# A change to a kernel

A Trainium2 kernel in raw Bass for eight cores. Each change is traced through the code before it is run; then its result is given, and at the end why.

## The inputs

From the reference program:

~~~python
kernel_name = 'mk_adaln_d1_jaxref_r8_4d2b70'
~~~

The reference program's inputs, by name, type and shape, before any split over the cores:

~~~text
L0_attn_x: float32 [8, 512, 128]
L0_attn_Wqkv: float32 [384, 128]
L0_attn_Wg: float32 [16, 128]
L0_attn_bg: float32 [16]
L0_attn_Wb: float32 [16, 128]
L0_attn_bb: float32 [16]
L0_attn_Wout: float32 [128, 128]
L0_ffn_norm1_w: float32 [128]
L0_ffn_norm2_w: float32 [128]
L0_ffn_wq: float32 [128, 128]
L0_ffn_wk: float32 [128, 128]
L0_ffn_wv: float32 [128, 128]
L0_ffn_wo: float32 [128, 128]
L0_ffn_router_w: float32 [128, 8]
L0_ffn_sh_gate: float32 [128, 256]
L0_ffn_sh_up: float32 [128, 256]
L0_ffn_sh_down: float32 [256, 128]
L0_ffn_e_gate: float32 [8, 128, 256]
L0_ffn_e_up: float32 [8, 128, 256]
L0_ffn_e_down: float32 [8, 256, 128]
L0_c: float32 [8, 128]
L0_wmod: float32 [128, 768]
~~~

## The kernel

This version passes the check below. Parts that the changes do not touch are left out, as marked.

~~~python
from contextlib import ExitStack
import concourse.bass as bass
from concourse import mybir
F32 = mybir.dt.float32
BF16 = mybir.dt.bfloat16
F32R = mybir.dt.float32r
ALU = mybir.AluOpType
ACT = mybir.ActivationFunctionType
AX = mybir.AxisListType.X
AXY = mybir.AxisListType.XY
P = 128
def adaln_block(nc, x, c, wmod, w_in, w_out, biases, w_attn, w_rout, norms, w_experts, out):
    T, D = x.shape
    H = (w_in.shape[1] - 3 * D) // 2
    DH = D // H
    NT = T // P
    E = w_rout.shape[1]
    FF = w_experts.shape[2] // 3
    NF = FF // P
    NE = E + 1
    LN_EPS, RMS_EPS, L2_EPS = 1e-5, 1e-6, 1e-12
    SCALE = float(DH) ** -0.5
    assert D == P and NT * P == T
    NSEG = P // H
    L = T // NSEG
    C = DH
    N = L // C
    R = 2 * DH
    HALF = N // 2
    PAIRED = 3
    PAIRED0 = 2
    WARM_START = 10
    WARM_H = 4
    WARM_TRANSFERS = 7
    WARM_SCORES = 1
    WARM_NORM = 4
    RHS_AT = 2
    NO = 4
    QPART = (0, 0, 0, 1, 1, 2)
    KPART = (0, 1, 2, 0, 1, 0)
    ROWS = DH * len(QPART)
    MROWS = 3
    NP = H // 2
    HT, TPH = T // 2, NT // 2
    NU = 2 * TPH
    PLACED = 2
    GP = 3
    GC = DH + 1
    NM = NE * NF
    LAG = 10
    NA = 8
    NGU = 4
    FIRST_WEIGHED = (3, 5)
    WPARTS = 2
    rows_dram = nc.dram_tensor("score_rows", [2, NP - PLACED, 2, DH, len(QPART), T], BF16, kind="Internal").ap()
    comb_dram = nc.dram_tensor("combine_rows", [2, TPH * E, P], F32, kind="Internal").ap()
    top = ExitStack()
    with top:
        def sem(name):
            return top.enter_context(nc.semaphore(name))
        def sb(name, shape, dt=F32, stack=top):
            return stack.enter_context(nc.sbuf_tensor(name, shape, dt))
        psum = top.enter_context(nc.psum_tensor("psum", [P, 8, 512], F32))
        def bank(i):
            return psum[:, i, :]
        x_tok = sb("x_tok", [P, NT, D])
        rows = sb("rows", [P, 4, D])
        ident = sb("ident", [P, P])
# ... lines 69 to 89 left out
        gb_col = sb("gb_col", [P, 1])
# ... lines 91 to 160 left out
        with ExitStack() as gdn:
            def gb(name, shape, dt=F32):
                return sb(name, shape, dt, gdn)
# ... lines 164 to 172 left out
            PPS = sum(N * (C - j) * R for j in range(C))
# ... lines 174 to 201 left out
            TB = C * HALF * R * DH
# ... lines 203 to 207 left out
            SS, SD = (NSEG - 1) * DH * DH, (NSEG - 1) * D
# ... lines 209 to 223 left out
        def fb(name, shape, dt=F32):
            return sb(name, shape, dt, ffn)
# ... lines 226 to 237 left out
        rest = fb("rest", [P, 2, T])
        negm = fb("negm", [P, 2, TPH, 2])
        mrest = fb("mrest", [P, 2, 2, TPH, 2])
        NX = 4
        mrows = fb("mrows", [P, 2, HT], BF16)
        ex = fb("ex", [P, NX, 2, 2 * HT])
        cb_first = fb("cb_first", [P, E, TPH, P])
        after = ex[:, :, :, :].rearrange("p b k t -> p (b k t)")
        SL = max(NGU * HT, 2 * 2 * HT)
        sl = after[:, 0:NGU * HT].rearrange("p (b t) -> p b t", t=HT)
        cb = (cb_first, after[:, SL:SL + E * HT].rearrange("p (e t n) -> p e t n", e=E, n=P))
        hid = ks[:, :, :, :].rearrange("p g j t -> p (g j t)").bitcast(F32).rearrange("p (b t) -> p b t", t=HT)
        NH = hid.shape[1]
        ct = fb("ct", [P, 2, HT])
        rc = fb("rc", [P, TPH, 2 * GP])
        ctx = fb("ctx", [P, NT, D])
        ctxT = fb("ctxT", [P, T])
        x3 = fb("x3", [P, NT, D])
        h2T = fb("h2T", [P, T])
        rt = fb("rt", [P, 5, TPH, E])
        r1 = fb("r1", [P, 8, TPH])
        comb = fb("comb", [P, TPH, E])
        combT = fb("combT", [TPH * E, P])
        h2_hi = fb("h2_hi", [P, T], F32R)
        h2_lo = fb("h2_lo", [P, T], F32R)
        act_hi = fb("act_hi", [P, NA, HT], F32R)
        act_lo = fb("act_lo", [P, NA, HT], F32R)
        dT = fb("dT", [P, T])
        s_ao = sem("attention1_out")
# ... lines 267 to 286 left out
        s_ring = sem("ring_units")
# ... lines 288 to 296 left out
        s_pv = sem("weighted_values")
# ... lines 298 to 303 left out
        s_lgm = sem("logits_less_max")
        s_lge = sem("logits_exp")
        s_dd = sem("top_two_difference")
        s_de = sem("top_two_exp")
        s_cm = sem("combine_weights")
        s_cmT = sem("combT_out")
        s_cst = sem("combine_stored")
        s_cld = [[sem(f"combine_spread{h}_{i}") for i in range(4)] for h in range(2)]
        s_gu = sem("gate_and_up_products")
        s_sl = sem("silu")
        s_whi = sem("expert_weights_high")
        s_wlo = sem("expert_weights_low")
        s_h2hi = sem("h2_high")
        s_h2lo = sem("h2_low")
        s_prod = sem("silu_times_up")
        s_wtd = sem("expert_hidden_weighted")
# ... lines 320 to 322 left out
        s_dn = sem("expert_down")
        s_dT = sem("dT_out")
        s_fin = sem("block_out")
        s_st = sem("stored")
        s_normw = sem("norm_weights_scaled")
        NWA, NWF = 3, 3
        turns = [(h, p) for h in range(2) for p in range(NP)]
        NW = len(turns)
# ... lines 331 to 337 left out
        TAIL = (("context_rows", 1, 3), ("output_projection", 6, 4), ("residual", 6, 4), ("rms", 7, 6),
# ... lines 339 to 343 left out
        LAST_SLOT = max(at for _, at, _ in TAIL)
        FIRST_TAIL = (NP + 2) * NU + 4
        def tail_at(h, slot):
            return [(kind, h, 0) for kind, *at in TAIL if at[h] == slot]
        def attention_window(w):
            steps = []
            for i in range(NU):
                steps += tail_at(0, w * NU + i - FIRST_TAIL)
                if w + 1 < PLACED and i in (0, 2):
                    steps.append(("place_q" if i == 0 else "place_k", w + 1, 0))
                if i % 2 == 0 and 0 <= w - 3 < NW:
                    steps.append(("values", w - 3, i // 2))
                    if i == 2 and w - 3 == groups[group_of[w - 3]][-1]:
                        steps.append(("weighted", group_of[w - 3], 0))
                if i % 2 == 1 and 0 <= w - 2 < NW:
                    steps.append(("shifted", w - 2, i // 2))
                if i == 2 and 0 <= w - 1 < NW:
                    steps += [("split", w - 1, 0), ("maxima", w - 1, 0)]
                    if w >= 2 and w - 2 < WPARTS * NE:
                        steps.append(("weights_low", (w - 2) // WPARTS, (w - 2) % WPARTS))
                    steps.append(("beside", w - 1, 0))
                if i == 3 and 0 <= w - 3 < NW and w - 3 == groups[group_of[w - 3]][-1]:
                    steps.append(("context", group_of[w - 3], 0))
                if i == 2 and w % WPARTS == 1 and w // WPARTS < NE:
                    steps.append(("weights_high", w // WPARTS, 0))
                if w < NW:
                    steps.append(("scores", w, i))
            return steps
        def expert_steps():
            last = NW - 1
            steps = [("values", last, 0)]
            for slot in range((NW + 2) * NU - FIRST_TAIL, LAST_SLOT + 1):
                steps += tail_at(0, slot)
            steps += [("gate_up", 0, 0), ("values", last, 1), ("weighted", len(groups) - 1, 0), ("silu", 0, 0), ("gate_up", 1, 0), ("silu", 1, 0)]
            weighed = hidden = 0
            for u in range(2 * NM + LAG):
                if 2 <= u < 2 * NM:
                    steps += [("gate_up", u, 0), ("silu", u, 0)]
                if u == 2:
                    steps.append(("context", len(groups) - 1, 0))
                steps += tail_at(1, u)
                for h in range(2):
                    late = u - h * NM - FIRST_WEIGHED[h] + 1
                    limit = min(h * NM + NF + max(2 * late, 0), (h + 1) * NM, u)
                    while h * NM <= weighed < limit:
                        if weighed % NM >= NF:
                            steps.append(("weigh", weighed, 0))
                        weighed += 1
                while hidden < min(u - 1, max(weighed - (u < 2 * NM), NF)):
                    steps.append(("hidden", hidden, 0))
                    hidden += 1
                if u >= LAG:
                    steps.append(("down", u - LAG, 0))
                if u - LAG == NM + 1:
                    steps.append(("down_out", 0, 0))
                if u - LAG == NM + 9:
                    steps.append(("block_out", 0, 0))
            return steps + [("down_out", 1, 0), ("block_out", 1, 0)]
        order = [("place_q", 0, 0), ("place_k", 0, 0)]
        for w in range(NW + 2):
            order += attention_window(w)
        left = [step for e in range(NE) for step in [("weights_high", e, 0)] + [("weights_low", e, i) for i in range(WPARTS)] if step not in order]
        order += left
        order += expert_steps()
        readers = {"place_q": (s_rel_act, "place_q"), "place_k": (s_rel_act, "place_k"), "maxima": (s_rel_act, "maxima"),
                   "scores": (s_rel_dve, "scores"), "context": (s_rel_dve, "context"),
                   "context_rows": (s_rel_act, "context_rows"), "output_projection": (s_rel_dve, "residual"),
                   "h2_rows": (s_rel_act, "h2_rows"), "logits": (s_rel_dve, "best_logit"),
                   "combine_rows": (s_rel_dve, "combine_out"), "block_out": (s_rel_dve, "block_out")}
        second_down = ("down", NM, 0)
        ring = [u for u in order if u[0] in readers or u == second_down]
        place_of = {u: i for i, u in enumerate(ring)}
        def released(u):
            reader, kind = readers[u[0]]
            until = order.index((kind, u[1], u[2])) + 1
            kinds = [k for r, k in readers.values() if r is reader]
            return reader, sum(1 + (s[0] == "place_k" and s[1] > 0) for s in order[:until] if s[0] in kinds)
        def ring_bank(u):
            return bank(place_of[u] % 3)
        def tiles(h):
            return range(h * TPH, (h + 1) * TPH)
        def half_of(h):
            return slice(h * HT, (h + 1) * HT)
        block = top.enter_context(nc.Block())
        @block.sync
        def _(sp):
            sp.dma_start(x_tok[:, :, :], x.rearrange("(t p) d -> p t d", p=P)).then_inc(s_x, 16)
            sp.dma_start(w_in_sb[:, :], w_in).then_inc(s_w, 16)
            sp.dma_start(bias_sb[:, :], biases).then_inc(s_w, 16)
            sp.dma_start(w_out_sb[:, :], w_out).then_inc(s_w, 16)
            sp.dma_start(w_attn_sb[:, :, :], w_attn).then_inc(s_wf, 16)
            sp.dma_start(w_rout_sb[:, :], w_rout).then_inc(s_wf, 16)
            sp.dma_start(norm_w[:, :], norms).then_inc(s_wf, 16)
            sp.wait_ge(s_oT, 1)
            for e in range(2):
                sp.dma_start(w_raw[:, e, :], w_experts[:, e, :]).then_inc(s_we[e], 16)
            def store(i, first, n, part, broadcast, ready, value):
                sp.wait_ge(ready, value)
                src = parts[PLACED * 2 * DH:P, i, part:part + 1, :] if broadcast else parts[PLACED * 2 * DH:P, i, part:part + n, :]
                if broadcast and n > 1:
                    src = src.broadcast_to([P - PLACED * 2 * DH, n, T])
                dst = rows_dram[i].rearrange("p g d r t -> (p g d) r t")
                sp.dma_start(dst[:, first:first + n, :], src).then_inc(s_stored[i], 16)
            store(0, 0, 3, 0, True, s_p1, 1)
            store(1, 5, 1, 0, True, s_p1, 2)
            store(0, 3, 2, 1, True, s_p2, 1)
            store(1, 3, 2, 0, False, s_p2, 2)
            store(0, 5, 1, 2, True, s_p3[0], 1)
            store(1, 0, 3, 0, False, s_p3[1], 1)
            sp.wait_ge(s_rows_set, 1)
            for i in range(2):
                sp.wait_ge(s_stored[i], 16 * 3)
                for g in range(2):
                    dst = (ks[:, g] if i else qs)[64 * g:64 * g + ROWS, PLACED:NP, :]
                    sp.dma_start(dst, rows_dram[i, :, g].rearrange("p d r t -> (d r) p t")).then_inc(s_spread[i], 16)
            for e in range(2, NE):
                sp.wait_ge(s_wlo, WPARTS * (e - 1))
                sp.dma_start(w_raw[:, e % 2, :], w_experts[:, e, :]).then_inc(s_we[e % 2], 16)
            for h in range(2):
                sp.wait_ge(s_cmT, h + 1)
                sp.dma_start(comb_dram[h], combT[:, :]).then_inc(s_cst, 16)
                sp.wait_ge(s_cst, 16 * (h + 1))
                if h:
                    sp.wait_ge(s_pv, 2 * NW)
                spread = comb_dram[h].rearrange("(t e) n -> e t n", e=E)
                per = E // 4
                for e in range(E):
                    sp.dma_start(cb[h][:, e], spread[e].partition_broadcast(P)).then_inc(s_cld[h][e // per], 16)
            for tt in range(NT):
                sp.wait_ge(s_fin, tt + 1)
                sp.dma_start(out[tt * P:(tt + 1) * P, :], x_tok[:, tt, :]).then_inc(s_st, 16)
            sp.wait_ge(s_st, 16 * NT)
            sp.wait_ge(s_cst, 32)
        @block.gpsimd
        def _(pool):
            done = [0]
            def link(ins):
                done[0] += 1
                ins.then_inc(s_pch, 1)
                pool.wait_ge(s_pch, done[0])
# ... lines 484 to 493 left out
            pool.wait_ge(s_const, 4 + E)
            def root(s_from, value, src, small, dst, s_to):
                n = dst.shape[1]
                pool.wait_ge(s_from, value)
                link(pool.tensor_tensor(above[:, 0:n], src, eps_wide[:, small, 0:n], ALU.add))
                pool.tensor_tensor(dst, above[:, 0:n], minus_half[:, 0:n], ALU.pow).then_inc(s_to, 1)
# ... lines 500 to 544 left out
            for i in range(PAIRED):
                pool.wait_ge(s_tb, C + 2 * i + 2)
                pool.tensor_tensor(tb[:, 1, 2 * i], tb[:, 1, 2 * i], tb[:, 1, 2 * i + 1], ALU.add).then_inc(s_tb_pairs, 1)
            link(pool.memset(v_ext[:, :, :, :], 0.0))
            for j in range(GP):
# ... lines 550 to 552 left out
            for n in range(1, N - 1):
# ... lines 554 to 557 left out
                pool.tensor_tensor(oprod[:, n % NO], py[:, n, :, DH:R].unsqueeze(2).broadcast_to([P, C, R, DH]),
                                   sh[:, n].unsqueeze(1).broadcast_to([P, C, R, DH]), ALU.mult).then_inc(s_op, 1)
            pool.wait_ge(s_pps, 2)
            link(pool.memset(qs[:, PLACED:NP, :], 0.0))
            for g in range(2):
                own, other = slice(64 * g, 64 * (g + 1)), slice(64 * (1 - g), 64 * (2 - g))
                link(pool.memset(ks[own, g, PLACED:NP, :], 1.0))
                link(pool.memset(ks[other, g, :, :], 0.0))
            pool.sem_inc(s_rows_set, 1)
            root(s_var2, NT, mv[:, :, 1], 0, rstd[:, :], s_rstd2)
            root(s_rms, NT, sums[:, :], 1, rstd_f[:, :], s_rmss)
            def split_maxima(w):
                pool.wait_ge(*released(("scores", w, NU - 1)))
                if w >= 2:
                    pool.wait_ge(s_ring, place_of[("maxima", w - 2, 0)] + 1)
                hi, mid, lo = (mpad[:, w % 2].rearrange("p t (g c) -> p t g c", g=2)[:, :, :, ROWS + i] for i in range(MROWS))
                m, a, b = negm[:, w % 2], mrest[:, w % 2, 0], mrest[:, w % 2, 1]
                link(pool.tensor_copy(hi, m))
                link(pool.tensor_tensor(a, m, hi, ALU.subtract))
                link(pool.tensor_copy(mid, a))
                pool.tensor_tensor(lo, a, mid, ALU.subtract).then_inc(s_mpart, 1)
            def maxima_beside(w):
                h, p = turns[w]
                pool.wait_ge(*released(("maxima", w, 0)))
                if p >= PLACED:
                    pool.wait_ge(s_spread[0], 32)
                pool.tensor_tensor(qs[:, p, half_of(h)], mrows[:, w % 2, :], qs[:, p, half_of(h)], ALU.add).then_inc(s_beside, 1)
            def weights_low(e, i):
                pool.wait_ge(s_whi, e + 1)
                piece = slice(i * 3 * FF // WPARTS, (i + 1) * 3 * FF // WPARTS)
                pool.tensor_tensor(w_lo[:, e, piece], w_raw[:, e % 2, piece], w_hi[:, e, piece], ALU.subtract).then_inc(s_wlo, 1)
            def hidden_low(u):
                pool.wait_ge(s_ahi, u + 1)
                pool.tensor_tensor(act_lo[:, u % NA, :], hid[:, u % NH, :], act_hi[:, u % NA, :], ALU.subtract).then_inc(s_alo, 1)
            for kind, a, b in order:
                if kind == "split":
# ... lines 594 to 612 left out
        def _(act):
# ... lines 614 to 660 left out
            def by_token_out(turn, g):
                act.wait_ge(s_t1, turn + 1)
                dst = tok16[:, g // 2, :, :, 4 * (g % 2):4 * (g % 2) + 4].rearrange("t s h r -> t r (s h)")
                act.activation(dst, psum[0:L, g, :].rearrange("t (r c) -> t r c", r=4), ACT.Copy).then_inc(s_tok, 1)
# ... lines 665 to 690 left out
            def placed_q(p):
                u = ("place_q", p, 0)
                act.wait_ge(s_ring, place_of[u] + 1)
                act.activation(qs[:, p, :], ring_bank(u), ACT.Copy).then_inc(s_rel_act, 1)
            def placed_k(p):
                u = ("place_k", p, 0)
                act.wait_ge(s_ring, place_of[u] + 1)
                for g in range(1 if p == 0 else 2):
                    own = slice(64 * g, 64 * (g + 1))
                    act.activation(ks[own, g, p, :], ring_bank(u)[own], ACT.Identity, bias=ones_rows[own, 0:1]).then_inc(s_rel_act, 1)
            def maxima_out(w):
                u = ("maxima", w, 0)
                act.wait_ge(s_ring, place_of[u] + 1)
                if w >= 2:
                    act.wait_ge(s_beside, w - 1)
                act.activation(mrows[:, w % 2, :], ring_bank(u)[:, 0:HT], ACT.Copy).then_inc(s_rel_act, 1)
            def exponentials(n):
                act.wait_ge(s_x2, n + 1)
                if n >= NX:
                    act.wait_ge(s_pv, n - NX + 1)
                act.activation(ex[:, n % NX], psum[:, 3 + 2 * (n % 2):5 + 2 * (n % 2), :], ACT.Exp, scale=SCALE).then_inc(s_ex, 1)
            def weighted(g):
                if g == len(groups) - 1:
                    act.activation(pause[:, :], eps_wide[:, 0, 0:1], ACT.Silu)
                act.wait_ge(s_pv, 2 * groups[g][-1] + 2)
                if g >= 2:
                    act.wait_ge(s_ring, place_of[("context", g - 2, 0)] + 1)
                act.activation(ct[:, g % 2, :], bank(7)[:, 0:HT], ACT.Copy).then_inc(s_ct, 1)
            def weights_high(e):
                act.wait_ge(s_we[e % 2], 16 * (e // 2 + 1))
                act.activation(w_hi[:, e, :], w_raw[:, e % 2, :], ACT.Copy).then_inc(s_whi, 1)
            def context_rows_out(h):
                u = ("context_rows", h, 0)
                act.wait_ge(s_ring, place_of[u] + 1)
                act.activation(ctxT[:, half_of(h)], ring_bank(u)[:, 0:HT], ACT.Copy).then_inc(s_rel_act, 1)
            def squares(h):
                for tt in tiles(h):
                    act.wait_ge(s_x3, tt + 1)
                    act.activation(t512[:, tt, :], x3[:, tt, :], ACT.Square, accum_out=sums[:, tt:tt + 1]).then_inc(s_rms2, 1)
            def h2_rows_out(h):
                u = ("h2_rows", h, 0)
                act.wait_ge(s_ring, place_of[u] + 1)
                act.activation(h2T[:, half_of(h)], ring_bank(u)[:, 0:HT], ACT.Copy, scale=norm_w[:, 1:2]).then_inc(s_rel_act, 1)
                act.wait_ge(*released(u))
                act.activation(h2_hi[:, half_of(h)], h2T[:, half_of(h)], ACT.Copy).then_inc(s_h2hi, 1)
            def silu(u):
                act.wait_ge(s_gu, u + 1)
                act.activation(sl[:, u % NGU, :], bank(3 + u % NGU)[:, 0:HT], ACT.Silu).then_inc(s_sl, 1)
            def hidden_high(u):
                if u % NM < NF:
                    act.wait_ge(s_prod, u + 1)
                else:
                    act.wait_ge(s_wtd, u + 1 - (u // NM + 1) * NF)
                if u >= NA:
                    act.wait_ge(s_dn, u - NA + 1)
                act.activation(act_hi[:, u % NA, :], hid[:, u % NH, :], ACT.Copy).then_inc(s_ahi, 1)
            for kind, a, b in order:
# ... lines 748 to 765 left out
                elif kind == "logits_exp":
                    act.wait_ge(s_lgm, a + 1)
                    act.activation(rt[:, 1], rt[:, 0], ACT.Exp).then_inc(s_lge, 1)
                elif kind == "difference_exp" and a == 0:
                    act.wait_ge(s_dd, 1)
                    act.activation(r1[:, 5, :], r1[:, 4, :], ACT.Exp).then_inc(s_de, 1)
                elif kind == "silu":
                    silu(a)
                elif kind == "hidden":
                    hidden_high(a)
                elif kind == "down_out":
                    act.wait_ge(s_dn, (a + 1) * NM)
                    src = ring_bank(second_down) if a else bank(7)
                    act.activation(dT[:, half_of(a)], src[:, 0:HT], ACT.Copy, scale=gb_col[:, 0:1]).then_inc(s_dT, 1)
        @block.vector
        def _(dve):
            count = [0]
            def link(ins):
                count[0] += 1
                ins.then_inc(s_vch, 1)
                dve.wait_ge(s_vch, count[0])
# ... lines 787 to 799 left out
            link(dve.tensor_copy(gb_col[:, :], bank(1)[:, 2:3]))
            dve.tensor_scalar(scale_shift[:, 1:2], bank(1)[:, 1:2], 1.0, None, ALU.add).then_inc(s_cols, 1)
            dve.wait_ge(s_rstd, 1)
            dve.wait_ge(s_var, NT)
# ... lines 804 to 835 left out
            def decay(k):
                link(dve.tensor_tensor(flat[:, :, k * C:C * C:C + 1], flat[:, :, (k - 1) * C:(C - 1) * C:C + 1], a[:, :, k:C], ALU.mult))
# ... lines 838 to 912 left out
            def row_of(j):
                return rows[:, j, :].unsqueeze(1).broadcast_to([P, NT, D])
# ... lines 915 to 942 left out
            def values_out(j):
                for tt in range(NT):
                    pairs = v_ext[:, tt].rearrange("p (j g) c -> p j g c", g=2)[:, j:NP:GP, :, GC * j:GC * j + DH]
                    dve.tensor_copy(pairs, bank(5).rearrange("p (t j g d) -> p t j g d", t=NT, g=2, d=DH)[:, tt, j:NP:GP]).then_inc(s_v, 1)
# ... lines 947 to 954 left out
            def row_maximum(w, i):
                u = ("scores", w, i)
                dve.wait_ge(s_ring, place_of[u] + 1)
                if i == 0 and w >= 2:
                    dve.wait_ge(s_mpart, w - 1)
                dve.tensor_reduce(negm[:, w % 2, i // 2, i % 2:i % 2 + 1], ring_bank(u), AX, ALU.max, negate=True).then_inc(s_rel_dve, 1)
            def context(g):
                u = ("context", g, 0)
                h, first = turns[groups[g][0]]
                n = 2 * len(groups[g])
                dve.wait_ge(s_ring, place_of[u] + 1)
                got = ring_bank(u)[:, 0:TPH * 2 * GP * GC].rearrange("p (t h c) -> p t h c", t=TPH, c=GC)[:, :, 0:n]
                link(dve.reciprocal(rc[:, :, 0:n], got[:, :, :, DH]))
                mine = ctx[:, h * TPH:(h + 1) * TPH, 2 * first * DH:(2 * first + n) * DH]
                link(dve.tensor_tensor(mine.rearrange("p t (h d) -> p t h d", d=DH),
                                       got[:, :, :, 0:DH], rc[:, :, 0:n].unsqueeze(3).broadcast_to([P, TPH, n, DH]), ALU.mult))
                dve.sem_inc(s_rel_dve, 1)
                dve.sem_inc(s_ctx, 1)
            def residual(h):
                u = ("output_projection", h, 0)
                dve.wait_ge(s_ring, place_of[u] + 1)
                for tt in tiles(h):
                    at = tt % TPH * D
                    dve.tensor_tensor(x3[:, tt, :], xf[:, tt, :], ring_bank(u)[:, at:at + D], ALU.add).then_inc(s_x3, 1)
                dve.wait_ge(s_x3, (h + 1) * TPH)
                dve.sem_inc(s_rel_dve, 1)
            def rms_scale(h):
                dve.wait_ge(s_rms2s, h + 1)
                for tt in tiles(h):
                    dve.tensor_scalar(xr[:, tt, :], x3[:, tt, :], rstd_f[:, tt:tt + 1], None, ALU.mult).then_inc(s_xr2, 1)
            def h2_rest(h):
                dve.wait_ge(s_h2hi, h + 1)
                dve.tensor_tensor(h2_lo[:, half_of(h)], h2T[:, half_of(h)], h2_hi[:, half_of(h)], ALU.subtract).then_inc(s_h2lo, 1)
            def wide(i):
                return r1[:, i, :].unsqueeze(2).broadcast_to([P, TPH, E])
            def best_logit(h):
                u = ("logits", h, 0)
                dve.wait_ge(s_ring, place_of[u] + 1)
                lg = ring_bank(u)[:, 0:TPH * E].rearrange("p (t e) -> p t e", t=TPH)
                link(dve.tensor_reduce(r1[:, 1, :], lg, AX, ALU.max))
                link(dve.tensor_tensor(rt[:, 0], lg, wide(1), ALU.subtract))
                dve.sem_inc(s_rel_dve, 1)
                dve.sem_inc(s_lgm, 1)
            def first_of(pick):
                link(dve.tensor_reduce(r1[:, 1, :], pick, AX, ALU.max))
                link(dve.tensor_tensor(pick, pick, wide(1), ALU.is_equal))
            def find_first():
                link(dve.scalar_tensor_tensor(rt[:, 2], rt[:, 0], 0.0, rank[:, :, :], ALU.is_ge, ALU.mult))
                first_of(rt[:, 2])
            def find_second():
                link(dve.scalar_tensor_tensor(rt[:, 3], rt[:, 2], -3e38, rt[:, 0], ALU.mult, ALU.add))
                link(dve.tensor_reduce(r1[:, 3, :], rt[:, 3], AX, ALU.max))
                link(dve.tensor_tensor(rt[:, 4], rt[:, 3], wide(3), ALU.is_equal))
                link(dve.tensor_tensor(rt[:, 4], rt[:, 4], rank[:, :, :], ALU.mult))
                first_of(rt[:, 4])
            def difference(h):
                dve.wait_ge(s_lge, h + 1)
                link(dve.tensor_reduce(r1[:, 2, :], rt[:, 1], AX, ALU.add))
                link(dve.reciprocal(r1[:, 2, :], r1[:, 2, :]))
                link(dve.tensor_tensor(rt[:, 1], rt[:, 1], rt[:, 4], ALU.mult))
                link(dve.tensor_reduce(r1[:, 4, :], rt[:, 1], AX, ALU.add))
                link(dve.scalar_tensor_tensor(r1[:, 4, :], r1[:, 4, :], 1.0, r1[:, 2, :], ALU.subtract, ALU.mult))
                dve.sem_inc(s_dd, 1)
            def shares(h):
                dve.wait_ge(s_de, h + 1)
                link(dve.tensor_scalar(r1[:, 6, :], r1[:, 5, :], 1.0, None, ALU.add))
                link(dve.reciprocal(r1[:, 6, :], r1[:, 6, :]))
                link(dve.tensor_tensor(r1[:, 7, :], r1[:, 5, :], r1[:, 6, :], ALU.mult))
            def combine():
                link(dve.tensor_tensor(rt[:, 2], rt[:, 2], wide(6), ALU.mult))
                link(dve.tensor_tensor(rt[:, 4], rt[:, 4], wide(7), ALU.mult))
                link(dve.tensor_tensor(comb[:, :, :], rt[:, 2], rt[:, 4], ALU.add))
                dve.sem_inc(s_cm, 1)
            def combine_out(h):
                u = ("combine_rows", h, 0)
                dve.wait_ge(s_ring, place_of[u] + 1)
                if h:
                    dve.wait_ge(s_cst, 16)
                link(dve.tensor_copy(combT[:, :], ring_bank(u)[0:TPH * E, 0:P]))
                dve.sem_inc(s_rel_dve, 1)
                dve.sem_inc(s_cmT, 1)
            def product(u):
                dve.wait_ge(s_sl, u + 1)
                if u >= NH:
                    dve.wait_ge(s_alo, u - NH + 1)
                dve.tensor_tensor(hid[:, u % NH, :], bank(3 + u % NGU)[:, HT:2 * HT], sl[:, u % NGU, :], ALU.mult).then_inc(s_prod, 1)
            def weigh(u):
                h, e = u // NM, u % NM // NF - 1
                if u % NF == 0 and e % (E // 4) == 0:
                    dve.wait_ge(s_cld[h][e // (E // 4)], 16 * (E // 4))
                dve.wait_ge(s_prod, u + 1)
                dve.tensor_tensor(hid[:, u % NH, :], hid[:, u % NH, :], cb[h][:, e].rearrange("p t n -> p (t n)"), ALU.mult).then_inc(s_wtd, 1)
            def block_out(h):
                u = ("block_out", h, 0)
                dve.wait_ge(s_y0, h + 1)
                dve.wait_ge(s_ring, place_of[u] + 1)
                for tt in tiles(h):
                    at = tt % TPH * P
                    dve.tensor_tensor(x_tok[:, tt, :], x_tok[:, tt, :], ring_bank(u)[:, at:at + P], ALU.add).then_inc(s_fin, 1)
            for kind, a, b in order:
                if kind == "scores":
# ... lines 1056 to 1085 left out
        def _(pe):
            def keep_warm(n, dst, rhs):
                for _ in range(n):
                    pe.matmul(dst, ident[:, :], rhs, start=True, stop=True)
# ... lines 1090 to 1112 left out
            def lanes_of(b, comp):
                for d in range(DH):
                    src = qkv[:, comp].rearrange("p s (h d) -> p d (s h)", d=DH)[:, d, :]
                    last = pe.transpose(bank(b)[:, d * L:(d + 1) * L], src, ident[0:L, 0:L])
                last.then_inc(s_lanes, 1)
# ... lines 1118 to 1148 left out
            def output_factors(f):
                half = slice(f * HALF, (f + 1) * HALF)
                dst = bank(2 + f).rearrange("p (n i r) -> p n i r", n=HALF, r=R)
                for j in range(C):
                    pe.wait_ge(s_pp, j + 1)
                    pe.matmul(dst[:, :, j:C, :], ident[:, :], pp[j][:, half], start=(j == 0), stop=False, skip_group_check=True)
                pe.wait_ge(s_qg, 1)
                pe.matmul(dst[:, :, :, DH:R], ident[:, :], qg[:, half], start=False, stop=True, skip_group_check=True).then_inc(s_pps, 1)
# ... lines 1157 to 1219 left out
            def by_token(b, lhsT, rhs, n=D):
                for tt in range(NT):
                    last = pe.matmul(bank(b)[:, tt * n:(tt + 1) * n], lhsT[:, tt * P:(tt + 1) * P], rhs, start=(tt == 0), stop=True, skip_group_check=True)
                return last
            pe.wait_ge(s_oT, 1)
            for tt in range(NT):
                dst = bank(4 + tt // 2)[:, tt % 2 * D:(tt % 2 + 1) * D]
                pe.matmul(dst, oT[:, tt * P:(tt + 1) * P], w_out_sb[:, :], start=False, stop=True, skip_group_check=True).then_inc(s_ao, 1)
            pe.wait_ge(s_var2, NT)
            keep_warm(WARM_NORM, bank(2), oT[:, :])
# ... lines 1230 to 1233 left out
            pe.wait_ge(s_hTf, 1)
            pe.wait_ge(s_hTf_dve, 1)
            for i in range(2):
                pe.matmul(bank(3 + i), w_attn_sb[:, i, :], hTf[:, :], start=True, stop=True).then_inc(s_qk, 1)
            by_token(5, hTf, w_attn_sb[:, 2, :]).then_inc(s_vp, 1)
            def take(u):
                i = place_of[u]
                if i >= 3:
                    pe.wait_ge(*released(ring[i - 3]))
                return ring_bank(u)
            def placement(kind, p):
                i = 0 if kind == "place_q" else 1
                dst = take((kind, p, 0))
                pe.wait_ge(s_p3[i], 1)
                pe.wait_ge(s_place, 1 + GP + 2 * len(QPART))
                for part in range(3):
                    last = pe.matmul(dst, place[:, i, part, p, :], parts[:, i, part, :], start=(part == 0), stop=(part == 2))
                last.then_inc(s_ring, 1)
            def scores(w, i):
                h, p = turns[w]
# ... lines 1254 to 1257 left out
                if i == 0 and p < PLACED:
                    pe.wait_ge(*released(("place_k", p, 0)))
                elif i == 0:
                    for loaded in s_spread:
# ... lines 1262 to 1264 left out
                tt, g = h * TPH + i // 2, i % 2
                pe.matmul(dst, qs[:, p, tt * P:(tt + 1) * P], ks[:, g, p, :], start=True, stop=True).then_inc(s_ring, 1)
            def maxima(w):
                dst = take(("maxima", w, 0))
                pe.wait_ge(s_mpart, w + 1)
                for tt in range(TPH):
                    last = pe.matmul(dst[:, tt * P:(tt + 1) * P], mpad[:, w % 2, tt, :], ident_bf[:, :], start=(tt == 0), stop=True, skip_group_check=True)
                last.then_inc(s_ring, 1)
# ... lines 1273 to 1287 left out
            def values(w, j):
                p = turns[w][1]
                n, g_turns = 2 * w + j, groups[group_of[w]]
                first, final = n == 2 * g_turns[0], n == 2 * g_turns[-1] + 1
                pe.wait_ge(s_ex, n + 1)
                if first and group_of[w]:
                    pe.wait_ge(s_ct, group_of[w])
                for i in range(2):
                    for g in range(2):
                        at = 32 * (2 * i + g)
                        last = pe.matmul(bank(7)[at:at + 32, 0:HT], v_ext[:, 2 * j + i, 2 * p + g, :], ex[:, n % NX, i, half_of(g)],
                                         start=first, stop=final, tile_position=(0, at))
                last.then_inc(s_pv, 1)
            def contexts(g):
                dst = take(("context", g, 0))
                pe.wait_ge(s_ct, g + 1)
                n = 2 * GP * GC
                for tt in range(TPH):
                    last = pe.matmul(dst[:, tt * n:(tt + 1) * n], ct[:, g % 2, tt * P:(tt + 1) * P], gather[:, :, :, :].rearrange("p j g c -> p (j g c)"),
                                     start=(tt == 0), stop=True, skip_group_check=True)
                last.then_inc(s_ring, 1)
            def transposed(u, src, h):
                dst = take(u)
                for i, tt in enumerate(tiles(h)):
                    last = pe.transpose(dst[:, i * P:(i + 1) * P], src[:, tt, :], ident[:, :])
                last.then_inc(s_ring, 1)
            def projected(u, lhsT, rhs, h, n):
                dst = take(u)
                for i, tt in enumerate(tiles(h)):
                    last = pe.matmul(dst[:, i * n:(i + 1) * n], lhsT[:, tt * P:(tt + 1) * P], rhs, start=(i == 0), stop=True, skip_group_check=True)
                last.then_inc(s_ring, 1)
            def exactly(dst, w, rhs_hi, rhs_lo, start, stop):
                e, columns = w
                pe.matmul(dst, w_hi[:, e, columns], rhs_hi, start=start, stop=False, skip_group_check=True)
                pe.matmul(dst, w_lo[:, e, columns], rhs_hi, start=False, stop=False, skip_group_check=True)
                return pe.matmul(dst, w_hi[:, e, columns], rhs_lo, start=False, stop=stop, skip_group_check=True)
            def weights(u, which):
                at = which * FF + u % NF * P
                return u % NM // NF, slice(at, at + P)
            def gate_up(u):
                h = u // NM
                if u % NM == 0:
                    pe.wait_ge(s_h2lo, h + 1)
                if u < NM and u % NF == 0:
                    pe.wait_ge(s_wlo, WPARTS * (u // NF + 1))
                if u >= NGU:
                    pe.wait_ge(s_prod, u - NGU + 1)
                else:
                    pe.wait_ge(s_ex, 2 * NW - 1 + u // 2)
                dst = bank(3 + u % NGU)
                exactly(dst[:, 0:HT], weights(u, 0), h2_hi[:, half_of(h)], h2_lo[:, half_of(h)], True, True)
                exactly(dst[:, HT:2 * HT], weights(u, 1), h2_hi[:, half_of(h)], h2_lo[:, half_of(h)], True, True).then_inc(s_gu, 1)
            def down(u):
                if u == 0:
                    pe.wait_ge(s_ct, len(groups))
                dst = take(second_down) if u == NM else ring_bank(second_down) if u > NM else bank(7)
                pe.wait_ge(s_alo, u + 1)
                exactly(dst[:, 0:HT], weights(u, 2), act_hi[:, u % NA, :], act_lo[:, u % NA, :], u % NM == 0, u % NM == NM - 1).then_inc(s_dn, 1)
                if u == NM:
                    pe.sem_inc(s_ring, 1)
            for kind, a, b in order:
                u = (kind, a, b)
                if kind in ("place_q", "place_k"):
                    placement(kind, a)
                elif kind == "scores":
                    scores(a, b)
# ... lines 1354 to 1364 left out
                elif kind == "output_projection":
                    pe.wait_ge(*released(("context_rows", a, 0)))
                    projected(u, ctxT, w_attn_sb[:, 3, :], a, D)
                elif kind == "h2_rows":
                    pe.wait_ge(s_xr2, (a + 1) * TPH)
                    transposed(u, xr, a)
                elif kind == "logits":
                    pe.wait_ge(*released(("h2_rows", a, 0)))
                    projected(u, h2T, w_rout_sb[:, :], a, E)
                elif kind == "combine_rows":
                    pe.wait_ge(s_cm, a + 1)
                    pe.transpose(take(u)[0:TPH * E, 0:P], comb[:, :, :].rearrange("p t e -> p (t e)"), ident[:, :]).then_inc(s_ring, 1)
                elif kind == "gate_up":
                    gate_up(a)
                elif kind == "down":
                    down(a)
                elif kind == "block_out":
                    pe.wait_ge(s_dT, a + 1)
                    dst = take(u)
                    for i, tt in enumerate(tiles(a)):
                        last = pe.transpose(dst[:, i * P:(i + 1) * P], dT[:, tt * P:(tt + 1) * P], ident[:, :])
                    last.then_inc(s_ring, 1)
NCORES = 8
def build(nc, shapes):
    args = [nc.dram_tensor(name, shape, F32, kind="ExternalInput").ap() for name, shape in shapes]
    out = nc.dram_tensor("out", shapes[0][1], F32, kind="ExternalOutput").ap()
    adaln_block(nc, *args, out)
def kernel(L0_attn_x, L0_attn_Wqkv, L0_attn_Wg, L0_attn_bg, L0_attn_Wb, L0_attn_bb, L0_attn_Wout,
# ... lines 1393 to 1397 left out
    def arr(a):
        return np.ascontiguousarray(a)
    x = arr(L0_attn_x)
    D = x.shape[2]
    H = L0_attn_Wg.shape[0]
    w_in = arr(np.concatenate([arr(L0_attn_Wqkv), arr(L0_attn_Wg), arr(L0_attn_Wb)], axis=0).T)
    biases = arr(np.tile(np.stack([arr(L0_attn_bg), arr(L0_attn_bb)], axis=1), (P // H, 1)))
# ... lines 1405 to 1421 left out
~~~

## The check

Each version is built for the chip and then run in the instruction-level simulator with its race detector on. The run must end, and the outputs must be finite and agree with the reference within bounds. A version can fail by a data race, a semaphore race, a deadlock, NaN or inf, wrong values, a read of memory that it has not written, or a refusal by the build. The simulator fills memory that was never written with NaN and refuses most reads of bytes that still belong to an earlier tile.

## Change 1, to the kernel above

~~~diff
--- before.py
+++ after.py
@@ -50,10 +50,11 @@
     LAG = 10
     NA = 8
     NGU = 4
-    FIRST_WEIGHED = (3, 5)
+    FIRST_WEIGHED = (3, 3)
+    EP = 2
+    NSPREAD = E // EP
     WPARTS = 2
     rows_dram = nc.dram_tensor("score_rows", [2, NP - PLACED, 2, DH, len(QPART), T], BF16, kind="Internal").ap()
-    comb_dram = nc.dram_tensor("combine_rows", [2, TPH * E, P], F32, kind="Internal").ap()
     top = ExitStack()
     with top:
         def sem(name):
@@ -241,11 +242,8 @@
         NX = 4
         mrows = fb("mrows", [P, 2, HT], BF16)
         ex = fb("ex", [P, NX, 2, 2 * HT])
-        cb_first = fb("cb_first", [P, E, TPH, P])
         after = ex[:, :, :, :].rearrange("p b k t -> p (b k t)")
-        SL = max(NGU * HT, 2 * 2 * HT)
         sl = after[:, 0:NGU * HT].rearrange("p (b t) -> p b t", t=HT)
-        cb = (cb_first, after[:, SL:SL + E * HT].rearrange("p (e t n) -> p e t n", e=E, n=P))
         hid = ks[:, :, :, :].rearrange("p g j t -> p (g j t)").bitcast(F32).rearrange("p (b t) -> p b t", t=HT)
         NH = hid.shape[1]
         ct = fb("ct", [P, 2, HT])
@@ -256,8 +254,9 @@
         h2T = fb("h2T", [P, T])
         rt = fb("rt", [P, 5, TPH, E])
         r1 = fb("r1", [P, 8, TPH])
-        comb = fb("comb", [P, TPH, E])
-        combT = fb("combT", [TPH * E, P])
+        comb = fb("comb", [P, TPH, 64])
+        combT = fb("combT", [64, HT], F32R)
+        pick = fb("pick", [64, E, P], F32R)
         h2_hi = fb("h2_hi", [P, T], F32R)
         h2_lo = fb("h2_lo", [P, T], F32R)
         act_hi = fb("act_hi", [P, NA, HT], F32R)
@@ -307,8 +306,7 @@
         s_de = sem("top_two_exp")
         s_cm = sem("combine_weights")
         s_cmT = sem("combT_out")
-        s_cst = sem("combine_stored")
-        s_cld = [[sem(f"combine_spread{h}_{i}") for i in range(4)] for h in range(2)]
+        s_pick = sem("expert_rows_picked")
         s_gu = sem("gate_and_up_products")
         s_sl = sem("silu")
         s_whi = sem("expert_weights_high")
@@ -369,19 +367,25 @@
                 if w < NW:
                     steps.append(("scores", w, i))
             return steps
-        def expert_steps():
+        def weighed_of(spread):
+            return spread // NSPREAD * NM + NF + (spread % NSPREAD + 1) * EP * NF if spread >= 0 else 0
+        def expert_steps(before):
             last = NW - 1
             steps = [("values", last, 0)]
             for slot in range((NW + 2) * NU - FIRST_TAIL, LAST_SLOT + 1):
                 steps += tail_at(0, slot)
             steps += [("gate_up", 0, 0), ("values", last, 1), ("weighted", len(groups) - 1, 0), ("silu", 0, 0), ("gate_up", 1, 0), ("silu", 1, 0)]
-            weighed = hidden = 0
+            weighed = hidden = spread = 0
             for u in range(2 * NM + LAG):
                 if 2 <= u < 2 * NM:
                     steps += [("gate_up", u, 0), ("silu", u, 0)]
                 if u == 2:
                     steps.append(("context", len(groups) - 1, 0))
                 steps += tail_at(1, u)
+                while spread < 2 * NSPREAD and ("combine_out", spread // NSPREAD, 0) in before + steps and \
+                        weighed >= weighed_of(spread - 2):
+                    steps.append(("spread", spread // NSPREAD, spread % NSPREAD))
+                    spread += 1
                 for h in range(2):
                     late = u - h * NM - FIRST_WEIGHED[h] + 1
                     limit = min(h * NM + NF + max(2 * late, 0), (h + 1) * NM, u)
@@ -394,7 +398,7 @@
                     hidden += 1
                 if u >= LAG:
                     steps.append(("down", u - LAG, 0))
-                if u - LAG == NM + 1:
+                if u - LAG == NM - 1:
                     steps.append(("down_out", 0, 0))
                 if u - LAG == NM + 9:
                     steps.append(("block_out", 0, 0))
@@ -404,22 +408,31 @@
             order += attention_window(w)
         left = [step for e in range(NE) for step in [("weights_high", e, 0)] + [("weights_low", e, i) for i in range(WPARTS)] if step not in order]
         order += left
-        order += expert_steps()
+        order += expert_steps(order)
         readers = {"place_q": (s_rel_act, "place_q"), "place_k": (s_rel_act, "place_k"), "maxima": (s_rel_act, "maxima"),
                    "scores": (s_rel_dve, "scores"), "context": (s_rel_dve, "context"),
                    "context_rows": (s_rel_act, "context_rows"), "output_projection": (s_rel_dve, "residual"),
                    "h2_rows": (s_rel_act, "h2_rows"), "logits": (s_rel_dve, "best_logit"),
                    "combine_rows": (s_rel_dve, "combine_out"), "block_out": (s_rel_dve, "block_out")}
-        second_down = ("down", NM, 0)
-        ring = [u for u in order if u[0] in readers or u == second_down]
+        ring = [u for u in order if u[0] in readers or u[0] == "spread"]
         place_of = {u: i for i, u in enumerate(ring)}
+        bank_of, last_in, before_in = {}, {}, {}
+        for u in ring:
+            spreading = any(s[0] == "spread" for s in bank_of)
+            if u[0] == "spread":
+                b = 1 + u[2] % 2
+            else:
+                b = 0 if spreading else place_of[u] % 3
+            bank_of[u], before_in[u], last_in[b] = b, last_in.get(b), u
         def released(u):
+            if u[0] == "spread":
+                return s_wtd, (u[1] * NSPREAD + u[2] + 1) * EP * NF
             reader, kind = readers[u[0]]
             until = order.index((kind, u[1], u[2])) + 1
             kinds = [k for r, k in readers.values() if r is reader]
             return reader, sum(1 + (s[0] == "place_k" and s[1] > 0) for s in order[:until] if s[0] in kinds)
         def ring_bank(u):
-            return bank(place_of[u] % 3)
+            return bank(bank_of[u])
         def tiles(h):
             return range(h * TPH, (h + 1) * TPH)
         def half_of(h):
@@ -459,21 +472,10 @@
             for e in range(2, NE):
                 sp.wait_ge(s_wlo, WPARTS * (e - 1))
                 sp.dma_start(w_raw[:, e % 2, :], w_experts[:, e, :]).then_inc(s_we[e % 2], 16)
-            for h in range(2):
-                sp.wait_ge(s_cmT, h + 1)
-                sp.dma_start(comb_dram[h], combT[:, :]).then_inc(s_cst, 16)
-                sp.wait_ge(s_cst, 16 * (h + 1))
-                if h:
-                    sp.wait_ge(s_pv, 2 * NW)
-                spread = comb_dram[h].rearrange("(t e) n -> e t n", e=E)
-                per = E // 4
-                for e in range(E):
-                    sp.dma_start(cb[h][:, e], spread[e].partition_broadcast(P)).then_inc(s_cld[h][e // per], 16)
             for tt in range(NT):
                 sp.wait_ge(s_fin, tt + 1)
                 sp.dma_start(out[tt * P:(tt + 1) * P, :], x_tok[:, tt, :]).then_inc(s_st, 16)
             sp.wait_ge(s_st, 16 * NT)
-            sp.wait_ge(s_cst, 32)
         @block.gpsimd
         def _(pool):
             done = [0]
@@ -564,6 +566,9 @@
                 link(pool.memset(ks[own, g, PLACED:NP, :], 1.0))
                 link(pool.memset(ks[other, g, :, :], 0.0))
             pool.sem_inc(s_rows_set, 1)
+            pool.memset(comb[:, :, :], 0.0).then_inc(s_pick, 1)
+            first, second = (ident[0:64, g * 32:g * 32 + E].unsqueeze(2).broadcast_to([64, E, P]) for g in range(2))
+            pool.tensor_tensor(pick[:, :, :], first, second, ALU.add).then_inc(s_pick, 1)
             root(s_var2, NT, mv[:, :, 1], 0, rstd[:, :], s_rstd2)
             root(s_rms, NT, sums[:, :], 1, rstd_f[:, :], s_rmss)
             def split_maxima(w):
@@ -775,8 +780,7 @@
                     hidden_high(a)
                 elif kind == "down_out":
                     act.wait_ge(s_dn, (a + 1) * NM)
-                    src = ring_bank(second_down) if a else bank(7)
-                    act.activation(dT[:, half_of(a)], src[:, 0:HT], ACT.Copy, scale=gb_col[:, 0:1]).then_inc(s_dT, 1)
+                    act.activation(dT[:, half_of(a)], bank(7)[:, 0:HT], ACT.Copy, scale=gb_col[:, 0:1]).then_inc(s_dT, 1)
         @block.vector
         def _(dve):
             count = [0]
@@ -1023,14 +1027,17 @@
             def combine():
                 link(dve.tensor_tensor(rt[:, 2], rt[:, 2], wide(6), ALU.mult))
                 link(dve.tensor_tensor(rt[:, 4], rt[:, 4], wide(7), ALU.mult))
-                link(dve.tensor_tensor(comb[:, :, :], rt[:, 2], rt[:, 4], ALU.add))
+                dve.wait_ge(s_pick, 2)
+                twice = (rt[:, i].unsqueeze(2).broadcast_to([P, TPH, 2, E]) for i in (2, 4))
+                link(dve.tensor_tensor(comb[:, :, :].rearrange("p t (g c) -> p t g c", g=2)[:, :, :, 0:E], *twice, ALU.add))
                 dve.sem_inc(s_cm, 1)
             def combine_out(h):
                 u = ("combine_rows", h, 0)
                 dve.wait_ge(s_ring, place_of[u] + 1)
                 if h:
-                    dve.wait_ge(s_cst, 16)
-                link(dve.tensor_copy(combT[:, :], ring_bank(u)[0:TPH * E, 0:P]))
+                    dve.wait_ge(s_ring, place_of[("spread", 0, NSPREAD - 1)] + 1)
+                link(dve.tensor_copy(combT[:, :], ring_bank(u)[0:64, 0:HT]))
+                link(dve.tensor_tensor(combT[32:64, :], ring_bank(u)[32:64, 0:HT], combT[32:64, :], ALU.subtract))
                 dve.sem_inc(s_rel_dve, 1)
                 dve.sem_inc(s_cmT, 1)
             def product(u):
@@ -1040,10 +1047,11 @@
                 dve.tensor_tensor(hid[:, u % NH, :], bank(3 + u % NGU)[:, HT:2 * HT], sl[:, u % NGU, :], ALU.mult).then_inc(s_prod, 1)
             def weigh(u):
                 h, e = u // NM, u % NM // NF - 1
-                if u % NF == 0 and e % (E // 4) == 0:
-                    dve.wait_ge(s_cld[h][e // (E // 4)], 16 * (E // 4))
+                spread = ("spread", h, e // EP)
+                if u % NF == 0 and e % EP == 0:
+                    dve.wait_ge(s_ring, place_of[spread] + 1)
                 dve.wait_ge(s_prod, u + 1)
-                dve.tensor_tensor(hid[:, u % NH, :], hid[:, u % NH, :], cb[h][:, e].rearrange("p t n -> p (t n)"), ALU.mult).then_inc(s_wtd, 1)
+                dve.tensor_tensor(hid[:, u % NH, :], hid[:, u % NH, :], ring_bank(spread)[:, half_of(e % EP)], ALU.mult).then_inc(s_wtd, 1)
             def block_out(h):
                 u = ("block_out", h, 0)
                 dve.wait_ge(s_y0, h + 1)
@@ -1237,9 +1245,8 @@
                 pe.matmul(bank(3 + i), w_attn_sb[:, i, :], hTf[:, :], start=True, stop=True).then_inc(s_qk, 1)
             by_token(5, hTf, w_attn_sb[:, 2, :]).then_inc(s_vp, 1)
             def take(u):
-                i = place_of[u]
-                if i >= 3:
-                    pe.wait_ge(*released(ring[i - 3]))
+                if before_in[u]:
+                    pe.wait_ge(*released(before_in[u]))
                 return ring_bank(u)
             def placement(kind, p):
                 i = 0 if kind == "place_q" else 1
@@ -1340,11 +1347,17 @@
             def down(u):
                 if u == 0:
                     pe.wait_ge(s_ct, len(groups))
-                dst = take(second_down) if u == NM else ring_bank(second_down) if u > NM else bank(7)
+                if u == NM:
+                    pe.wait_ge(s_dT, 1)
                 pe.wait_ge(s_alo, u + 1)
-                exactly(dst[:, 0:HT], weights(u, 2), act_hi[:, u % NA, :], act_lo[:, u % NA, :], u % NM == 0, u % NM == NM - 1).then_inc(s_dn, 1)
-                if u == NM:
-                    pe.sem_inc(s_ring, 1)
+                exactly(bank(7)[:, 0:HT], weights(u, 2), act_hi[:, u % NA, :], act_lo[:, u % NA, :], u % NM == 0, u % NM == NM - 1).then_inc(s_dn, 1)
+            def spread(h, i):
+                dst = take(("spread", h, i))
+                if i == 0:
+                    pe.wait_ge(s_cmT, h + 1)
+                for g in range(EP):
+                    last = pe.matmul(dst[:, half_of(g)], pick[:, EP * i + g, :], combT[:, :], start=True, stop=True, skip_group_check=True)
+                last.then_inc(s_ring, 1)
             for kind, a, b in order:
                 u = (kind, a, b)
                 if kind in ("place_q", "place_k"):
@@ -1373,7 +1386,12 @@
                     projected(u, h2T, w_rout_sb[:, :], a, E)
                 elif kind == "combine_rows":
                     pe.wait_ge(s_cm, a + 1)
-                    pe.transpose(take(u)[0:TPH * E, 0:P], comb[:, :, :].rearrange("p t e -> p (t e)"), ident[:, :]).then_inc(s_ring, 1)
+                    dst = take(u)
+                    for t in range(TPH):
+                        last = pe.transpose(dst[0:64, t * P:(t + 1) * P], comb[:, t, :], ident[:, :])
+                    last.then_inc(s_ring, 1)
+                elif kind == "spread":
+                    spread(a, b)
                 elif kind == "gate_up":
                     gate_up(a)
                 elif kind == "down":
~~~

### Trace

1. The hunks, in order.
- Constants: `FIRST_WEIGHED` becomes (3, 3); `EP = 2` and `NSPREAD = E // EP` are added; `comb_dram` goes.
- Buffers: `cb_first`, `SL` and `cb` go; `comb` becomes [P, TPH, 64], `combT` [64, HT] F32R, and `pick` [64, E, P] F32R is new.
- Semaphores: `s_cst` and `s_cld` go, `s_pick` comes.
- Schedule: `spread` steps are added, and `down_out` of half 0 moves to `NM - 1`.
- Ring: `second_down` leaves and `spread` joins; `bank_of` and `before_in` replace `place_of % 3` and `ring[i - 3]`.
- sync: the combine store, its spreading loads and their waits go.
- gpsimd: a memset of `comb` and an add into `pick`.
- ACT: `down_out` always reads bank 7.
- DVE: `combine`, `combine_out` and `weigh` change.
- PE: `take`, `down`, the new `spread`, and `combine_rows` as TPH transposes.

2. Shapes. `gate_up` puts 2*HT fp32 in a bank, and `scores` writes T columns to a bank. These fit T = 512, TPH = 2, HT = 256. The `(g c)` split of 64 with g = 2 gives c = 32, so E is at most 32. `combine_rows` writes dst[0:64, 0:256], which is one bank. A spread writes EP*HT = 512 columns, also one bank. The two `start=True` matmuls of a spread use disjoint columns and nothing accumulates, so the second clearing of the bits harms nothing. This closes.

3. Is the high and low split right? Both column groups of `comb` hold the same weights, so rows 0..31 and 32..63 of the transpose are equal. `combT` first takes the copy as F32R, then rows 32:64 become the PSUM value minus the rounded copy. `link` separates the two instructions. The second has one PSUM input and one SBUF input, both at partition 32, which satisfies the limit of one PSUM tensor input in the Trainium skill. `pick[k, e]` is ident[k, e] + ident[k, 32 + e], so the matmul returns high plus low. The values come out right.

4. Who writes `comb` and `pick` before their reads? gpsimd does, with one `s_pick` increment each; `combine` waits for 2. PE reaches `pick` after `s_cmT`, which follows `combine` on DVE. Columns E..31 of each group are zero from the memset. `comb` and `pick` are allocated after the `gdn` stack closes, so they may lie over earlier buffers that another engine still reads. Those allocations are left out, so nothing can be established there.

5. Reuse of `combT` in half 1: `combine_out(1)` waits for `s_ring` past ("spread", 0, NSPREAD - 1), which the last matmul of that spread increments. PE matmuls complete in program order, so all earlier reads are over. This closes.

6. Spread banks. Taking E = 8 as a sample, NSPREAD = 4: half 0 uses banks 1, 2, 1, 2, and half 1 the same. `before_in` of spread 2 is spread 0, released at `s_wtd` >= 1*EP*NF. Spread 4 follows spread 2 in bank 1, released at 3*EP*NF. `expert_steps` appends a spread only once `weighed >= weighed_of(spread - 2)`, so the releasing `weigh` steps come earlier in `order`. At u = 0 the first two spreads go in, since `weighed_of` of a negative index is 0. No cycle arises here.

7. Bank 7. `down(NM)` waits for `s_dT` >= 1. ACT's `down_out(0)` follows `down(NM - 1)` in `order` and waits for `s_dn` >= NM. It needs nothing from `down(NM)`, so this wait can be met and the bank is free before reuse.

8. Bank 0 after the first spread. `b = 0 if spreading else place_of[u] % 3` sends every later unit outside the spreads to bank 0. Each therefore waits through `take` for the unit just before it there. For `context`, `output_projection`, `logits` and `combine_rows` the reader functions run `dve.sem_inc(s_rel_dve, 1)`; `context_rows` and `h2_rows` increment `s_rel_act`. Those waits have their increments.

9. What precedes ("block_out", 1, 0) in bank 0? `block_out(0)` is appended at u = NM + 19, and `block_out(1)` ends the list. `combine_rows(1)` must come before half 1's spreads, which feed `weigh` before the corresponding `down` steps, so it is not between the two block outputs. Spreads go to banks 1 and 2. Hence `before_in[("block_out", 1, 0)]` is ("block_out", 0, 0).

10. What does `released(("block_out", 0, 0))` ask for? The readers entry is `(s_rel_dve, "block_out")`. `until` is the index of that step plus one. `kinds` for `s_rel_dve` holds scores, context, residual, best_logit, combine_out and block_out. With K such steps before `block_out(0)`, the value is K + 1, the last unit standing for `block_out(0)` itself.

11. Who supplies that last unit? `row_maximum` gives one increment per scores step; `context`, `residual`, `best_logit` and `combine_out` give one each. That makes K. `block_out` ends in `.then_inc(s_fin, 1)` for each tile and has no increment of `s_rel_dve`. Can a later step on DVE supply it? After `block_out(0)` the only step of these kinds is `block_out(1)`, which itself waits for `s_ring` from the blocked PE unit and increments only `s_fin`.

12. Why did the old code not meet this? There `take` waited for `ring[i - 3]`. The ring ended with a unit such as `combine_rows(1)` or another, then `second_down`, `block_out(0)`, `block_out(1)`, so three places back from `block_out(1)` was not `block_out(0)`. The entry for `block_out` was never used as a release. The DVE dispatch lines are left out, but every printed reader function makes its own release increment, and this one makes none.

13. Consequence: `dst = take(u)` for `block_out(1)` leaves PE waiting for K + 1 while `s_rel_dve` stays at K. DVE waits in `block_out(1)` for `s_ring`, and sync waits for `s_fin` >= TPH + 1 before the next store. Nothing moves.

14. Weighing. The missing release is met on every schedule, at the last output half. The overlay question in step 4 is only possible and rests on unseen lines. The forecast is that the run hangs with PE at the second `block_out`.

Verdict before the run: it deadlocks (chance of passing: 8 in 100).

### Result

The version deadlocked.

~~~text
DeadlockException: Deadlock detected!
simulate(): machine quiescent with 11 timeline(s) still parked — deadlock:
  Core 0: PE is stuck at I-3274 (Matmult, kernel.py:1403): ring_released_dve (Sem200) is 76 and must be >= 77. Everything found on this core that adds to it has run; DVE I-1765 (EventSemaphore, just before kernel.py:1054) is the last in program order.
  Core 0: PL is stuck at I-3290 (EventSemaphore, just after kernel.py:596): barrier_Pool_Activation_PE_DVE_SP_gather (Sem96) is 1 and must be >= 4. PE I-3283 (Drain, just after kernel.py:1403) would add 1, but comes 3 instructions after I-3274, where PE is stuck; 2 more instructions would add to it.
  Core 0: SP is stuck at I-100 (DMACopy, kernel.py:477): block_out (Sem232) is 2 and must be >= 3. DVE I-1867 (TensorTensor, kernel.py:1061) would add 1, but DVE is stuck at it; 1 more instruction would add to it.
  Core 0: DVE is stuck at I-1867 (TensorTensor, kernel.py:1061): ring_units (Sem193) is 109 and must be >= 110. PE I-3275 (Matmult, kernel.py:1403) would add 1, but comes 1 instruction after I-3274, where PE is stuck.
  Core 0: ACT is stuck at I-3282 (EventSem
~~~

## Trying a fix

Steps 9 to 13 found it: PE's `ring_released_dve` at 76, needing 77, is K against K + 1. SP's `block_out` at 2 shows half 0 finished. `released` must name that count, `s_fin` at (h + 1) * TPH, and `block_out` must leave the `s_rel_dve` sum.

~~~diff
--- before.py
+++ after.py
@@ -414,5 +414,5 @@
                    "context_rows": (s_rel_act, "context_rows"), "output_projection": (s_rel_dve, "residual"),
                    "h2_rows": (s_rel_act, "h2_rows"), "logits": (s_rel_dve, "best_logit"),
-                   "combine_rows": (s_rel_dve, "combine_out"), "block_out": (s_rel_dve, "block_out")}
+                   "combine_rows": (s_rel_dve, "combine_out"), "block_out": (s_fin, "block_out")}
         ring = [u for u in order if u[0] in readers or u[0] == "spread"]
         place_of = {u: i for i, u in enumerate(ring)}
@@ -428,4 +428,6 @@
             if u[0] == "spread":
                 return s_wtd, (u[1] * NSPREAD + u[2] + 1) * EP * NF
+            if u[0] == "block_out":
+                return s_fin, (u[1] + 1) * TPH
             reader, kind = readers[u[0]]
             until = order.index((kind, u[1], u[2])) + 1
~~~

Half 0's two DVE additions each raise `s_fin` on completion, so PE's wait for 2 is met and also orders its writes to bank 0 after both reads. Half 1's increments come after that wait, through `s_ring`. No semaphore, buffer or instruction on DVE is added. The remaining risk is a race or wrong value that the hang hid. Passing is likely. Chance of passing: 84 in 100.

The patched version passed the check.

The pass confirms that the `s_fin` wait frees `block_out(1)`; the overlay in step 4 showed no fault, and the patched version was not run on a chip. The patch cures the fault and gives up nothing: the wait covers just the two reads of bank 0. "`block_out` must leave the `s_rel_dve` sum" is too strong: the new branch returns first, and by step 9's order no other release counts past `block_out(0)`. "`released` must name that count" is too strong as well: an increment of `s_rel_dve` by DVE once both additions of a half have completed would also supply the missing unit.

## Why change 1 failed

A release wait must ask for a count that the program's increments reach, and that they cannot reach before the reader has read the bank. Here `released` counted a unit for `block_out(0)` that DVE never adds to `s_rel_dve`. The line `b = 0 if spreading else place_of[u] % 3` gave `block_out(0)` a successor in its bank. Before the change `take` asked for `ring[i - 3]`, and only `block_out(1)` followed `block_out(0)` in the ring, so the wrong readers entry was not used as a release. By the code, a chip would hang too: no instruction supplies the count.

The trace in hindsight. The forecast of the trace was right. Steps 9 to 11 decided it, and they hold: bank 0's previous unit, the value K + 1, and the missing increment.

Step 6 took E = 8 as a sample; step 4 left the overlay of `comb` and `pick` open. The patched version keeps both places unchanged and passed, so the simulator found no fault there. Step 12 hedged on the ring's end without need: it suffices that `block_out(1)` is last and, by step 9's argument, comes right after `block_out(0)`.

To carry over. When a ring's slot rule changes so that a unit gains a successor it never had, check that the release wait computed for that unit can be met: some increment must really supply each unit of the count, and the last must come after the reader has read the bank. That DVE increments `s_rel_dve` in other steps is not enough.
